# A change to a kernel

A Trainium2 kernel in raw Bass. Each change is traced through the code before it is run; then its result is given, and at the end why.

## The inputs

From the reference program:

~~~python
kernel_name = 'mk_gps_d2_gnn_r16_f355c3'
~~~

The reference program's inputs, by name, type and shape:

~~~text
x: float32 [625, 768]
src: int32 [10000]
dst: int32 [10000]
edge_type_3: int32 [10000]
node_type_3: int32 [625]
L0_gnn_node_emb: float32 [3, 128]
L0_gnn_w_rel1: float32 [3, 896, 896]
L0_gnn_w_root1: float32 [896, 896]
L0_gnn_b1: float32 [896]
L0_gnn_w_rel2: float32 [3, 896, 768]
L0_gnn_w_root2: float32 [896, 768]
L0_gnn_b2: float32 [768]
L0_gnn_w_rel3: float32 [3, 768, 768]
L0_gnn_w_root3: float32 [768, 768]
L0_gnn_b3: float32 [768]
L0_mix_W_qkv: float32 [768, 2304]
L0_mix_b_qkv: float32 [2304]
L0_mix_W_proj: float32 [768, 768]
L0_mix_b_proj: float32 [768]
L0_mix_random_features: float32 [256, 64]
L0_ffn_w_fc: float32 [192, 768]
L0_ffn_b_fc: float32 [192]
L0_ffn_w_proj: float32 [768, 192]
L0_ffn_b_proj: float32 [768]
L0_ffn_alpha_e: float32 [3]
L0_ffn_alpha_r: float32 [3]
L1_gnn_W: float32 [768, 768]
L1_gnn_b: float32 [768]
L1_mix_W_qkv: float32 [768, 2304]
L1_mix_W_proj: float32 [768, 768]
L1_mix_b_proj: float32 [768]
L1_mix_gamma: float32 [768]
L1_mix_beta: float32 [768]
L1_mix_random_features: float32 [256, 64]
L1_ffn_Wg_s: float32 [1, 768, 1536]
L1_ffn_Wu_s: float32 [1, 768, 1536]
L1_ffn_Wd_s: float32 [1, 1536, 768]
L1_ffn_Wg_r: float32 [8, 768, 1536]
L1_ffn_Wu_r: float32 [8, 768, 1536]
L1_ffn_Wd_r: float32 [8, 1536, 768]
L1_ffn_W_router: float32 [768, 8]
L1_ffn_expert_bias: float32 [8]
~~~

## The kernel

This version passes the check below. Parts that the changes do not touch are left out, as marked.

~~~python
from contextlib import ExitStack
import numpy as np
import concourse.bass as bass
from concourse import mybir
F32 = mybir.dt.float32
F32R = mybir.dt.float32r
BF16 = mybir.dt.bfloat16
F16 = mybir.dt.float16
I32 = mybir.dt.int32
U32 = mybir.dt.uint32
ALU = mybir.AluOpType
ACT = mybir.ActivationFunctionType
AX = mybir.AxisListType
P = 128
NODES = 625
TT = (NODES + P - 1) // P
TS = [min(P, NODES - P * t) for t in range(TT)]
ROWS = [(t, 0, P) for t in range(TT - 1)] + [(TT - 1, 0, 112), (TT - 1, 112, TS[TT - 1])]
HN = 314
# ... lines 20 to 29 left out
HEADS = 12
PAIRS = HEADS // 2
DH = 64
VW = 2 * DH + 2
MF = 256
H_FF = 192
HP = 96
# ... lines 37 to 72 left out
    for c0, c1, src in parts:
# ... lines 74 to 116 left out
    return [(c, min(256, d_out - c)) for c in range(0, d_out, 256)]
def rgcn_chunks(w_rel, w_root):
    d_in, d_out = w_root.shape
    sides, chunks = (w_rel[0], w_rel[1], w_rel[2], w_root), []
    for c, w in column_cuts(d_out):
        for group in (sides[0:2], sides[2:4]) if w == P else [(m,) for m in sides]:
            chunks.append((d_in // P, w * len(group),
                           [(w * i, w * (i + 1), weight_view(m)[:, :, c:c + w]) for i, m in enumerate(group)]))
    return chunks
def split_product(pe, out, lhs, rhs, first, last):
    for i, (a, b) in enumerate(((0, 0), (0, 1), (1, 0))):
        mm = pe.matmul(out, lhs[a], rhs[b], start=(first and i == 0), stop=(last and i == 2))
    return mm
def split_product_wide(pe, bank_pair, lhs, rhs, first, last):
    for i, (a, b) in enumerate(((0, 0), (0, 1), (1, 0))):
        for h in range(2):
            mm = pe.matmul(bank_pair[:, h, 0:HN], lhs[a], rhs(b, h),
                           start=(first and i == 0), stop=(last and i == 2))
    return mm
def halves(t):
    return t.rearrange("p (h n) -> p h n", h=2)
def feature_major(t):
    return t[:].rearrange("p t d -> p (t d)")[:, 0:KD * NT].rearrange("p (j n) -> p j n", n=NT)
def signals(k, phase, names):
    return {name: k.sem(f"{phase}_{name}") for name in names}
class Link:
    def __init__(self, eng, sem):
        self.eng, self.sem, self.n = eng, sem, 0
    def __call__(self, ins):
        self.n += 1
        ins.then_inc(self.sem, 1)
        self.eng.wait_ge(self.sem, self.n)
def norm_stats(dve, link, k, src, mean_var):
    for t in range(TT):
        ts = TS[t]
        for h in range(2):
            ins = dve.bn_stats(k.bn[0:ts, t, h, :], src[0:ts, t, h * 384:(h + 1) * 384])
        link(ins)
        dve.bn_aggr(mean_var[0:ts, t, :], k.bn[0:ts, t, :, :].rearrange("p h s -> p (h s)"))
def rsqrt_of_var(dve, link, k, s):
    link(dve.tensor_copy(k.ve[:, 0:1], k.mv[:, 0, 1:2]))
    link(dve.tensor_scalar(k.ve[:], k.mv[:, :, 1], EPS, None, ALU.add))
    rsqrt_of_ve(dve, link, k, s)
def rsqrt_of_ve(dve, link, k, s):
    dve.tensor_copy(k.tmp5[:], k.ve[:]).then_inc(s["var_ready"], 1)
    dve.wait_ge(s["root_ready"], 1)
    link(dve.reciprocal(k.rstd[:], k.root[:]))
    link(dve.tensor_tensor(k.tmp5[:], k.rstd[:], k.rstd[:], ALU.mult))
    link(dve.tensor_tensor(k.tmp5[:], k.tmp5[:], k.ve[:], ALU.mult))
    link(dve.tensor_scalar(k.tmp5[:], k.tmp5[:], -0.5, 1.5, ALU.mult, ALU.add))
    link(dve.tensor_tensor(k.rstd[:], k.rstd[:], k.tmp5[:], ALU.mult))
VALUE_LEADS = (0, 1, 2, 7, 3)
LEAD_CHUNKS = 4
def phase_attend(k, name, second, rf=None):
    FUNC = ACT.Exp if second else ACT.Relu
    KV_SCALE = 1.0 / MF if second else 1.0 / (DH * MF)
    with ExitStack() as ctx:
        k.begin(ctx)
        st = k.streams[name]
        vw, lo_at = (VW, DH + 2) if second else (P, DH)
        vt = k.sb(f"{name}_v", [P, TT, HEADS, vw], F32R)
        early = k.a[:].rearrange("p t d -> p (t d)")
        vf = early[:, 0:512].rearrange("p (a n) -> p a n", a=2)
        rff = early[:, 512:512 + MF]
        rfin = early[:, 1024:1024 + 2 * DH].rearrange("p (a d) -> p a d", a=2) if second else k.features_in
        qk = k.sb(f"{name}_qk", [P, 2, 2, NT], F32R)
        phik = k.sb(f"{name}_phik", [P, TT, 2, 512], F32R)
        phiq = k.sb(f"{name}_phiq", [P, 4, 2, NT], F32R)
        at_f = feature_major(k.a)
        kv = k.sb(f"{name}_kv", [P, 2, 4, P], F32R)
        kvf = k.sb(f"{name}_kvf", [P, 4, P], F32)
        kvt = k.sb(f"{name}_kvt", [P, 4, DH], F32)
        rf2 = k.sb(f"{name}_rf2", [P, 2, MF], F32R)
        by_value = None if second else k.sb(f"{name}_by_value", [P, 2, MF], F32)
        if second:
            scratch = k.x[:].rearrange("p t d -> p (t d)")
            pf = scratch[:, 0:2 * NT].rearrange("p (a n) -> p a n", a=2)
# ... lines 194 to 200 stand in the diff
        else:
            bv, bq, bp = k.v_bias, k.qk_bias, k.out_bias
        s = signals(k, name, (
            "saved", "rf_in", "chain", "ones_set", "rf_turned", "rf_bd", "rf_hi", "rf_ready", "kn_mm", "kn_f", "v_mm", "v_f", "v_hi",
            "v_lo", "qk_mm", "qk_hi", "qk_lo", "sq_hi", "sq_lo", "pk_mm", "pk_f", "pk_hi", "pk_lo",
            "pq_mm", "pq_f", "pq_hi", "pq_lo", "by_mm", "by_act", "by_dve", "kv_mm", "kv_part", "kv_f", "kv_hi", "kv_lo", "at_mm", "den_f", "num_f",
            "at_out"))
        st.freed.update({n: (s["v_mm"], TT * (c + 1)) for c, n in enumerate(V_CHUNK)})
        st.freed.update({n: (s["qk_mm"], 2 * (p + 1)) for p, n in enumerate(PAIR_CHUNK)})
        block = ctx.enter_context(k.nc.Block())
        KEYS, QUERIES = 1, 0
        qk_pair = {KEYS: k.pair[1], QUERIES: k.pair[2]}
        def qk_count(p, a):
            return 2 * p + (1 if a == KEYS else 2)
        def key_bank(t):
            return k.banks[6 + t % 2][0:TS[t], 0:512]
        def norm_bank():
            return k.banks[7]
        def query_pair(m):
            return k.pair[0] if m % 2 == 0 else k.pair[3]
        def kv_bank(hd):
            if not second:
                return k.pair[1][:, hd, MF:2 * MF].rearrange("p (e v) -> p e v", v=P)
            return k.pair[1][:, hd, 0:2 * VW].rearrange("p (e v) -> p e v", v=VW)
        def value_bank(i):
            return k.banks[VALUE_LEADS[i] if second and i < TT else i % 2]
        def own(hd):
            return slice(hd * DH, (hd + 1) * DH)
        def other(hd):
            return slice((1 - hd) * DH, (2 - hd) * DH)
        def num_pair(hd):
            return k.pair[0] if hd == 0 else k.pair[3 if second else 1]
        @block.sync
        def _(sp):
            if second:
                for t, r0, r1 in ROWS:
                    sp.dma_start(k.x_dram[t * P + r0:t * P + r1, :], k.x[r0:r1, t, :]).then_inc(s["saved"], 16)
            stream_loads(sp, st, LEAD_CHUNKS if second else RING_SLOTS)
        @block.gpsimd
# ... lines 240 to 254 stand in the diff
        @block.tensor
        def _(pe):
            def values(c):
                pe.wait_ge(*st.split(V_CHUNK[c]))
                wh = st.views(V_CHUNK[c])
                for t in range(TT):
                    i = c * TT + t
                    if second and i < TT - 1:
                        continue
                    if second and i == TT:
                        pe.wait_ge(s["v_lo"], 2)
                    elif second and i == TT + 1:
                        pe.wait_ge(s["v_lo"], 1)
                    elif i >= 2 and not (second and i < TT):
                        pe.wait_ge(s["v_lo"] if second else s["v_f"], i - 1)
                    for j in range(KD):
                        mm = split_product(pe, value_bank(i)[0:TS[t], 0:256],
                                           [k.xt[:, j, a, t * P:t * P + TS[t]] for a in range(2)],
                                           [w[:, j, :] for w in wh], j == 0, j == KD - 1)
                    mm.then_inc(s["v_mm"], 1)
            def project_unit(p, u):
                if p == PAIRS:
                    return
                a, j = (KEYS, QUERIES)[u // KD], u % KD
                n = PAIR_CHUNK[p]
                if u == 0:
                    pe.wait_ge(*st.split(n))
                    if p >= 2 and second:
                        pe.wait_ge(s["kv_f"], p - 1)
                    elif p >= 2:
                        pe.wait_ge(s["num_f"], 2 * (p - 2) + 1)
                mm = split_product_wide(pe, qk_pair[a], [w[:, j, a * P:(a + 1) * P] for w in st.views(n)],
                                        lambda b, h: k.xt[:, j, b, h * HN:(h + 1) * HN], j == 0, j == KD - 1)
                if j == KD - 1:
                    mm.then_inc(s["qk_mm"], 1)
            def key_norms(p):
                pe.wait_ge(s["sq_lo"], qk_count(p, KEYS))
                if p >= 1:
                    pe.wait_ge(s["pk_f"], TT * p)
                    pe.wait_ge(s["pq_hi"], 4 * p)
                    pe.wait_ge(s["den_f"], 2 * p - 1)
                    pe.wait_ge(s["num_f"], 2 * p - 1)
# ... lines 297 to 303 stand in the diff
                    key_norms(p)
                pe.wait_ge(s["qk_lo"], qk_count(p, KEYS))
                for t in range(TT):
                    i = p * TT + t
                    if i >= 2:
                        pe.wait_ge(s["pk_f"] if second else s["pk_lo"], i - 1)
                    if t < 2 and p >= 1 and not second:
                        pe.wait_ge(s["pq_lo"], 4 * p)
                    if second and t == 1:
                        pe.wait_ge(s["kn_f"], p + 1)
                    for hd in range(2):
                        out = key_bank(t)[:, hd * MF:(hd + 1) * MF]
                        for a in range(2):
                            mm = pe.matmul(out, qk[:, KEYS, hd, t * P:t * P + TS[t]], rf2[:, a, :],
                                           start=(a == 0), stop=(a == 1))
                    mm.then_inc(s["pk_mm"], 1)
                    project_unit(p + 1, t)
                project_unit(p + 1, TT)
            def features_q(p):
                for m in range(4):
                    i = p * 4 + m
                    if m == 0:
                        pe.wait_ge(s["qk_lo"], qk_count(p, QUERIES))
                        if p == 0:
                            pe.wait_ge(s["v_lo"], 3 * TT)
                        elif second:
                            pe.wait_ge(s["den_f"], 2 * p)
                            pe.wait_ge(s["num_f"], 2 * p)
                        else:
                            pe.wait_ge(s["num_f"], 2 * p)
                    if m == 1:
                        pe.wait_ge(s["pk_hi"] if second else s["pk_lo"], TT * (p + 1))
                    if m >= 2:
                        pe.wait_ge(s["pq_hi"] if second else s["pq_lo"], i - 1)
                    pair = query_pair(m)
                    hd, e = divmod(m, 2)
                    for a in range(2):
                        for h in range(2):
                            mm = pe.matmul(pair[:, h, 0:HN], rf2[:, a, e * P:(e + 1) * P],
                                           qk[:, QUERIES, hd, h * HN:(h + 1) * HN],
                                           start=(a == 0), stop=(a == 1 and not second))
# ... lines 345 to 354 stand in the diff
                    if second and m < 3:
                        project_unit(p + 1, KD + m)
                    elif m == 1:
                        for u in range(KD, KD + 3):
                            project_unit(p + 1, u)
            def lead_unit(u):
                if u == 0:
                    pe.wait_ge(*st.next.split(0))
                    pe.wait_ge(s["qk_lo"], qk_count(PAIRS - 1, QUERIES))
                    pe.wait_ge(s["sq_lo"], qk_count(PAIRS - 1, QUERIES))
                wh = st.next.views(0)
                for j in range(KD):
                    split_product(pe, k.banks[4 + u][0:TS[u], 0:256],
                                  [k.xt[:, j, a, u * P:u * P + TS[u]] for a in range(2)],
                                  [w[:, j, :] for w in wh], j == 0, j == KD - 1)
            def by_values(p):
                for hd in (1, 0):
                    for t in range(TT):
                        for a in range(2):
                            mm = pe.matmul(k.pair[1][:, hd, 0:MF], vt[0:TS[t], t, 2 * p + hd, :],
                                           phik[0:TS[t], t, a, hd * MF:(hd + 1) * MF], start=(t == 0 and a == 0),
                                           stop=(t == TT - 1 and a == 1))
                    mm.then_inc(s["by_mm"], 1)
            def turn_values(p, hd):
                if hd == 1:
                    pe.wait_ge(s["by_act"], p + 1)
                else:
                    pe.wait_ge(s["by_dve"], p + 1)
                for e in range(2):
                    mm = pe.transpose(kv_bank(hd)[:, e, :], by_value[:, hd, e * P:(e + 1) * P], k.ident[:])
                mm.then_inc(s["kv_mm"], 1)
            def keys_values(p):
                pe.wait_ge(s["pk_lo"], TT * (p + 1))
                if p + 1 < PAIRS:
                    pe.wait_ge(s["sq_hi"] if second else s["qk_lo"], qk_count(p + 1, KEYS))
                elif p >= 1:
                    pe.wait_ge(s["kv_f"] if second else s["num_f"], p if second else 2 * p - 1)
                if not second:
                    return by_values(p)
                for m in range(4):
                    hd, e = divmod(m, 2)
                    for t in range(TT):
                        for a in range(2):
                            mm = pe.matmul(kv_bank(hd)[:, e, :], phik[0:TS[t], t, a, m * P:(m + 1) * P],
                                           vt[0:TS[t], t, 2 * p + hd, :], start=(t == 0 and a == 0),
                                           stop=(t == TT - 1 and a == 1))
                mm.then_inc(s["kv_mm"], 1)
            def attend(p):
                pe.wait_ge(s["kv_lo"], p + 1 if second else 2 * p + 1)
                pe.wait_ge(s["pq_lo"], 4 * (p + 1))
                if not second:
                    pe.wait_ge(s["kv_f"], 2 * p + 2)
                for n, hd in enumerate((1, 0)):
                    if not second:
                        pe.wait_ge(s["kv_lo"], 2 * p + n + 1)
                    for m in (2 * hd, 2 * hd + 1):
                        if second:
                            mm = split_product_wide(pe, num_pair(hd), [kv[:, a, m, :] for a in range(2)],
                                                    lambda b, h: phiq[:, m, b, h * HN:(h + 1) * HN],
                                                    m == 2 * hd, m == 2 * hd + 1)
                            continue
                        for b in range(2):
                            for h in range(2):
                                mm = pe.matmul(num_pair(hd)[:, h, 0:HN], kv[:, 0, m, :], phiq[:, m, b, h * HN:(h + 1) * HN],
                                               start=(m == 2 * hd and b == 0), stop=(m == 2 * hd + 1 and b == 1))
                    mm.then_inc(s["at_mm"], 1)
            if second:
                pe.sem_inc(s["v_mm"], TT - 1)
            values(0)
            values(1)
            if second:
                pe.wait_ge(s["rf_in"], 16)
            for a in range(2):
                mm = pe.transpose(k.banks[7][0:DH, a * P:(a + 1) * P], rfin[:, a, :], k.ident[:])
            mm.then_inc(s["rf_turned"], 1)
            for u in range(2 * KD):
                project_unit(0, u)
            values(2)
            pe.wait_ge(s["rf_ready"], 1)
            for p in range(PAIRS):
                features_k(p)
                features_q(p)
                keys_values(p)
                if second:
                    for u in range(KD + 3, 2 * KD):
                        project_unit(p + 1, u)
                    if p == PAIRS - 1:
                        lead_unit(1)
                else:
                    turn_values(p, 1)
                    project_unit(p + 1, KD + 3)
                    turn_values(p, 0)
                    project_unit(p + 1, KD + 4)
                    project_unit(p + 1, KD + 5)
                attend(p)
        @block.scalar
        def _(act):
            if second:
                act.dma_start(rfin, rf.rearrange("(a p) d -> p a d", p=P)).then_inc(s["rf_in"], 16)
            def v_high(i):
                c, t = divmod(i, TT)
                dst = vt[0:TS[t], t, 4 * c:4 * c + 4, 0:DH]
                if second:
                    act.wait_ge(s["v_mm"], i + 1)
                    src = value_bank(i)[0:TS[t], 0:256]
                else:
                    act.wait_ge(s["v_f"], i + 1)
                    src = vf[0:TS[t], i % 2, :]
                act.activation(dst, src.rearrange("p (h d) -> p h d", d=DH), ACT.Copy).then_inc(s["v_hi"], 1)
            def qk_high(p, a, heads=(0, 1)):
                act.wait_ge(s["qk_mm"], qk_count(p, a))
                if p >= 1:
                    if a == KEYS:
                        act.wait_ge(s["pk_mm"], TT * p)
                    else:
                        act.wait_ge(s["pq_mm"], 4 * p)
                for hd in heads:
                    src, dst = qk_pair[a][own(hd), :, 0:HN], halves(qk[own(hd), a, hd, :])
                    if second:
                        ins = act.activation(dst, src, ACT.Copy)
                    else:
                        ins = act.activation(dst, src, ACT.Identity, bias=bq[own(hd), a * PAIRS + p:a * PAIRS + p + 1])
                    ins.then_inc(s["qk_hi"], 1)
            def squares(p, a):
                src = qk_pair[a][:, :, 0:HN]
                if p == 0:
                    act.wait_ge(s["saved"], 16 * len(ROWS))
                else:
# ... lines 483 to 489 stand in the diff
                v_high(i)
                if i % TT == TT - 1:
                    ring_high(act, st, 2 + i // TT)
            act.wait_ge(s["rf_bd"], 1)
            act.activation(rf2[:, 0, :], rff, ACT.Copy).then_inc(s["rf_hi"], 1)
            qk_high(0, KEYS)
            qk_high(0, QUERIES)
            if second:
                squares(0, KEYS)
                v_high(2 * TT)
                squares(0, QUERIES)
                v_high(2 * TT + 1)
                ring_high(act, st, 4)
            else:
                ring_high(act, st, 4)
                v_high(2 * TT)
                v_high(2 * TT + 1)
            for i in range(2 * TT + 2, 3 * TT):
                v_high(i)
            for p in range(PAIRS):
                for t in range(TT):
                    i = p * TT + t
                    act.wait_ge(s["pk_mm"], i + 1)
                    if p >= 1 and t == 0:
                        act.wait_ge(s["kv_mm"], p if second else 2 * p)
                    if second:
                        if t >= 2:
                            act.wait_ge(s["pk_lo"], i - 1)
                        elif p >= 1:
                            act.wait_ge(s["pq_lo"], 4 * p)
                        if t == 0:
                            act.wait_ge(s["kn_f"], p + 1)
                        for hd in range(2):
                            half = slice(hd * MF, (hd + 1) * MF)
                            ins = act.activation(pf[0:TS[t], t % 2, half], key_bank(t)[:, half], FUNC,
                                                 bias=key_norm[0:TS[t], 2 * t + hd:2 * t + hd + 1])
                        ins.then_inc(s["pk_f"], 1)
                        act.wait_ge(s["pk_f"], i + 1)
                        act.activation(phik[0:TS[t], t, 0, :], pf[0:TS[t], t % 2, 0:512], ACT.Copy).then_inc(s["pk_hi"], 1)
                    else:
                        act.activation(phik[0:TS[t], t, 0, :], key_bank(t), FUNC).then_inc(s["pk_hi"], 1)
                    if not second and p >= 1 and t in (1, 2):
                        qk_high(p, QUERIES, (t - 1,))
                if p + 1 < PAIRS:
                    qk_high(p + 1, KEYS, (0, 1) if second else (0,))
                for m in range(4):
                    i = p * 4 + m
                    src = query_pair(m)[:, :, 0:HN]
                    act.wait_ge(s["pq_mm"], i + 1)
                    if p >= 1 and m == 0:
                        act.wait_ge(s["at_mm"], 2 * p)
                    if second:
                        if m >= 2:
                            act.wait_ge(s["pq_lo"], i - 1)
                        else:
                            act.wait_ge(s["pk_lo"], TT * (p + 1))
                        act.activation(halves(pf[:, m % 2, :]), src, FUNC).then_inc(s["pq_f"], 1)
                    act.activation(halves(phiq[:, m, 0, :]), src, FUNC).then_inc(s["pq_hi"], 1)
                    if m == 0 and p + 1 < PAIRS and not second:
                        qk_high(p + 1, KEYS, (1,))
                    if m == 0 and p + 1 < PAIRS and second:
                        squares(p + 1, KEYS)
                    if m == 1 and not second and p + 5 <= len(st.chunks):
                        ring_high(act, st, p + 5)
                if second and p + 5 <= len(st.chunks):
                    ring_high(act, st, p + 5)
                if second:
                    act.wait_ge(s["kv_mm"], p + 1)
                    if p >= 1:
                        act.wait_ge(s["kv_f"], p)
                    for hd in range(2):
                        ins = act.activation(kvt[:, 2 * hd:2 * hd + 2, :], kv_bank(hd)[:, :, DH + 2:VW], ACT.Copy,
                                             scale=KV_SCALE)
                    ins.then_inc(s["kv_part"], 1)
                    act.wait_ge(s["kv_f"], p + 1)
                    act.activation(kv[:, 0, :, :], kvf[:], ACT.Copy).then_inc(s["kv_hi"], 1)
                else:
                    act.wait_ge(s["by_mm"], 2 * p + 1)
                    act.activation(by_value[:, 1, :], k.pair[1][:, 1, 0:MF], ACT.Copy).then_inc(s["by_act"], 1)
                    for n, hd in enumerate((1, 0)):
                        ms = slice(2 * hd, 2 * hd + 2)
                        act.wait_ge(s["kv_mm"], 2 * p + n + 1)
                        if p >= 1:
                            act.wait_ge(s["kv_f"], 2 * p)
                        act.activation(kvt[:, ms, :], kv_bank(hd)[:, :, DH:P], ACT.Copy, scale=KV_SCALE).then_inc(s["kv_part"], 1)
                        if n == 1:
                            continue
                        act.wait_ge(s["kv_f"], 2 * p + 1)
                        act.activation(kv[:, 0, ms, own(hd)], kvf[:, ms, own(hd)], ACT.Copy).then_inc(s["kv_hi"], 1)
                    act.wait_ge(s["kv_f"], 2 * p + 2)
                    act.activation(kv[:, 0, 0:2, own(0)], kvf[:, 0:2, own(0)], ACT.Copy).then_inc(s["kv_hi"], 1)
                if p + 1 < PAIRS and second:
                    qk_high(p + 1, QUERIES)
                if second:
                    if p >= 1:
                        act.wait_ge(s["at_out"], p)
                    for n, hd in enumerate((1, 0)):
                        act.wait_ge(s["at_mm"], 2 * p + n + 1)
                        act.activation(halves(den[own(hd), :]), num_pair(hd)[other(hd), :, 0:HN], ACT.Identity,
                                       bias=tiny[other(hd), 0:1]).then_inc(s["den_f"], 1)
                    if p + 1 < PAIRS:
                        squares(p + 1, QUERIES)
                else:
                    for n, hd in enumerate((1, 0)):
                        act.wait_ge(s["at_mm"], 2 * p + n + 1)
                        act.activation(halves(at_f[own(hd), p, :]), num_pair(hd)[other(hd), :, 0:HN], ACT.Copy)\
                            .then_inc(s["at_out"], 1)
        @block.vector
        def _(dve):
            link = Link(dve, s["chain"])
            if second:
                dve.memset(vt[:, :, :, DH + 1:DH + 2].bitcast(F32), 0.0)
                dve.memset(kvf[:], 0.0)
# ... lines 603 to 610 stand in the diff
                dst = vt[0:TS[t], t, 4 * c:4 * c + 4, lo_at:vw]
                hi = vt[0:TS[t], t, 4 * c:4 * c + 4, 0:DH].bitcast(F32)
                src = value_bank(i)[0:TS[t], 0:256] if second else vf[0:TS[t], i % 2, :]
                dve.wait_ge(s["v_hi"], i + 1)
                dve.tensor_tensor(dst, src.rearrange("p (h d) -> p h d", d=DH), hi, ALU.subtract).then_inc(s["v_lo"], 1)
            def values(c):
                for i in range(c * TT, (c + 1) * TT):
                    t = i - c * TT
                    if not second:
                        dve.wait_ge(s["v_mm"], i + 1)
                        if i >= 2:
                            dve.wait_ge(s["v_lo"], i - 1)
                        dve.tensor_tensor(vf[0:TS[t], i % 2, :], k.banks[i % 2][0:TS[t], 0:256],
                                          bv[0:TS[t], c * 256:(c + 1) * 256], ALU.add).then_inc(s["v_f"], 1)
                        if t >= 1:
                            v_low(i - 1)
                    else:
                        v_low(i)
                if not second:
                    v_low((c + 1) * TT - 1)
            def qk_low(p, a, heads=(0, 1)):
                for hd in heads:
                    dve.wait_ge(s["qk_hi"], 2 * qk_count(p, a) - 1 + hd)
                    src, hi = qk_pair[a][own(hd), :, 0:HN], halves(qk[own(hd), a, hd, :].bitcast(F32))
                    lo = halves(qk[other(hd), a, hd, :])
                    if second:
                        ins = dve.tensor_tensor(lo, src, hi, ALU.subtract)
                    else:
                        ins = dve.scalar_tensor_tensor(lo, src, bq[own(hd), a * PAIRS + p:a * PAIRS + p + 1], hi,
                                                       ALU.add, ALU.subtract)
                    if hd == 1:
                        ins.then_inc(s["qk_lo"], 1)
            def invert(q):
                quarter = den[:, q * (NT // 4):(q + 1) * (NT // 4)]
                return dve.reciprocal(quarter, quarter)
            def normalise(p):
                dve.wait_ge(s["num_f"], 2 * p + 2)
                dve.tensor_tensor(at_f[:, p, :], at_f[:, p, :], den, ALU.mult).then_inc(s["at_out"], 1)
            if not second:
                ring_low(dve, st, 1)
            values(0)
            ring_low(dve, st, 2)
            values(1)
            ring_low(dve, st, 3)
            dve.wait_ge(s["rf_turned"], 1)
            for hd in range(2):
                ins = dve.tensor_copy(rff[own(hd), :], k.banks[7][0:DH, 0:MF])
            ins.then_inc(s["rf_bd"], 1)
            dve.wait_ge(s["rf_bd"], 1)
            dve.wait_ge(s["rf_hi"], 1)
            dve.tensor_tensor(rf2[:, 1, :], rff, rf2[:, 0, :].bitcast(F32), ALU.subtract).then_inc(s["rf_ready"], 1)
            qk_low(0, KEYS)
            qk_low(0, QUERIES)
            if second:
                v_low(2 * TT)
                v_low(2 * TT + 1)
                ring_low(dve, st, 4)
                for i in range(2 * TT + 2, 3 * TT):
                    v_low(i)
            else:
                ring_low(dve, st, 4)
                values(2)
            for p in range(PAIRS):
                if second:
                    dve.wait_ge(s["kn_mm"], p + 1)
                    if p >= 1:
                        dve.wait_ge(s["pk_f"], TT * p)
                    dve.tensor_copy(key_norm[:, 0:2 * TT - 2], norm_bank()[:, 0:2 * TT - 2])
                    dve.tensor_copy(key_norm[0:TS[TT - 1], 2 * TT - 2:2 * TT], norm_bank()[0:TS[TT - 1], 2 * TT - 2:2 * TT])\
                        .then_inc(s["kn_f"], 1)
                for t in range(TT):
                    dve.wait_ge(s["pk_hi"], p * TT + t + 1)
                    hi = phik[0:TS[t], t, 0, :].bitcast(F32)
                    if second:
                        ins = dve.tensor_tensor(phik[0:TS[t], t, 1, :], pf[0:TS[t], t % 2, 0:512], hi, ALU.subtract)
                    else:
                        ins = dve.scalar_tensor_tensor(phik[0:TS[t], t, 1, :], key_bank(t), 0.0, hi, ALU.max, ALU.subtract)
                    ins.then_inc(s["pk_lo"], 1)
# ... lines 689 to 692 left out
                    if not second and p >= 1 and t in (1, 2):
                        qk_low(p, QUERIES, (t - 1,))
                if p + 1 < PAIRS:
                    qk_low(p + 1, KEYS, (0, 1) if second else (0,))
                for m in range(4):
# ... lines 698 to 705 left out
                    else:
                        ins = dve.scalar_tensor_tensor(halves(phiq[:, m, 1, :]), query_pair(m)[:, :, 0:HN], 0.0, halves(hi),
                                                       ALU.max, ALU.subtract)
                    ins.then_inc(s["pq_lo"], 1)
                    if m == 0 and p + 1 < PAIRS and not second:
                        qk_low(p + 1, KEYS, (1,))
# ... lines 712 to 715 left out
                if second:
# ... lines 717 to 720 left out
                    for hd in range(2):
                        ms = slice(2 * hd, 2 * hd + 2)
                        dve.scalar_tensor_tensor(kvf[:, ms, own(hd)], kv_bank(hd)[:, :, 0:DH], KV_SCALE, kvt[:, ms, :],
                                                 ALU.mult, ALU.add)
                        ins = dve.tensor_scalar(kvf[:, ms, other(hd)], kv_bank(hd)[:, :, DH:DH + 1].broadcast_to([P, 2, DH]),
# ... lines 726 to 729 left out
                else:
                    dve.wait_ge(s["by_mm"], 2 * p + 2)
                    dve.tensor_copy(by_value[:, 0, :], k.pair[1][:, 0, 0:MF]).then_inc(s["by_dve"], 1)
                    for n, hd in enumerate((1, 0)):
# ... lines 734 to 738 left out
                        dve.scalar_tensor_tensor(kvf[:, ms, own(hd)], kv_bank(hd)[:, :, 0:DH], KV_SCALE, kvt[:, ms, :],
                                                 ALU.mult, ALU.add).then_inc(s["kv_f"], 1)
                        dve.wait_ge(s["kv_hi"], 2 * p + n + 1)
                        dve.tensor_tensor(kv[:, 0, ms, other(hd)], kvf[:, ms, own(hd)],
                                          kv[:, 0, ms, own(hd)].bitcast(F32), ALU.subtract).then_inc(s["kv_lo"], 1)
                    if p < TT:
                        dve.tensor_tensor(k.x[0:TS[p], p, :], k.x[0:TS[p], p, :], bp[0:TS[p], :], ALU.add)
                if p + 1 < PAIRS and second:
                    qk_low(p + 1, QUERIES)
                for n, hd in enumerate((1, 0) if not second else ()):
                    at_part = halves(at_f[own(hd), p, :])
                    dve.wait_ge(s["at_out"], 2 * p + n + 1)
                    dve.tensor_tensor(at_part, num_pair(hd)[own(hd), :, 0:HN], at_part, ALU.add).then_inc(s["num_f"], 1)
                if second:
                    for n, hd in enumerate((1, 0)):
                        dve.wait_ge(s["at_mm"], 2 * p + n + 1)
                        dve.tensor_copy(halves(at_f[own(hd), p, :]), num_pair(hd)[own(hd), :, 0:HN]).then_inc(s["num_f"], 1)
# ... lines 756 to 763 left out
def phase_project(k, name, src, dst, edge_type, node_emb, node_type):
    flat = k.psum[:].rearrange("p b n -> p (b n)")
    with ExitStack() as ctx:
        k.begin(ctx)
        st = k.streams[name]
        at = k.gnn[:, RELS * TT * NT:(RELS * TT + 2 * KD) * NT].rearrange("p (j a n) -> p j a n", j=KD, a=2)
# ... lines 770 to 781 left out
        own = k.sb("own_type", [P, 1], F32)
# ... lines 783 to 827 left out
        def _(pool):
            k.clear_last(pool)
            pool.iota(own[:], [[0, 1]], base=0, channel_multiplier=1,
# ... lines 831 to 834 left out
        def _(pe):
            def check():
                pe.wait_ge(s["ones_r"], 1)
                pe.wait_ge(s["decoded"], TT)
                for r in range(RELS):
                    for u in range(TT):
                        for h in range(2):
                            pe.matmul(k.pair[0][:, h, 0:HN], k.ones[:], k.C[:, r, u, h * HN:(h + 1) * HN],
# ... lines 843 to 891 left out
            for t in range(TT):
                for h in range(2):
                    mm = pe.matmul(k.pair[2][:, h, 0:HN], k.ones[:], k.C[:, 0, t, h * HN:(h + 1) * HN],
# ... lines 895 to 923 left out
        def _(dve):
# ... lines 925 to 953 left out
            def type_rows():
                dve.wait_ge(s["own_made"], 1)
                for g in range(1, 4):
                    rows = slice(32 * g, 32 * (g + 1))
                    ins = dve.tensor_scalar(own[rows, :], own[rows, :], -32.0 * g, None, ALU.add)
# ... lines 959 to 961 left out
                dve.tensor_scalar(k.kind_rows[:, 0:NODES], type_f, own[:, 0:1], None, ALU.is_equal)
# ... lines 963 to 980 left out
            def steps_to_take():
# ... lines 982 to 984 left out
                link(dve.tensor_reduce(b, k.pair[0][:, :, 0:HN], AX.XY, ALU.add))
# ... lines 986 to 1047 left out
    pieces, seen = [], set()
# ... lines 1049 to 1299 left out
def phase_rgcn(k, name, h_in, h_out, d_in, d_out, bias, layer, led=0):
# ... lines 1301 to 1304 left out
    with ExitStack() as ctx:
# ... lines 1306 to 1330 left out
        begins, seen = {}, set()
# ... lines 1332 to 1361 left out
        def _(pe):
            def sum_counts(r):
                if r == 2:
                    pe.wait_ge(s["sum_read"], 2)
                for t in range(TT):
                    for h in range(2):
                        mm = pe.matmul(k.pair[2 + r % 2][:, h, 0:HN], k.ones[:], k.C[:, r, t, h * HN:(h + 1) * HN],
# ... lines 1369 to 1381 left out
            for job in jobs:
# ... lines 1383 to 1406 left out
                for m in range(cuts[c][1] // P):
                    i = g_at[c, r] + m
                    pair = k.pair[2 + i % 2]
# ... lines 1410 to 1413 left out
                    if kind == "G":
                        v, col = y_of[c, r]
                        pe.wait_ge(s["y_lo"], TT * (v + 1))
                        for t in range(TT):
                            for a in range(2):
                                for h in range(2):
                                    mm = pe.matmul(pair[:, h, 0:HN], y[0:TS[t], v % 2, t, a, col + m * P:col + (m + 1) * P],
                                                   k.C[0:TS[t], r, t, h * HN:(h + 1) * HN],
                                                   start=(t == 0 and a == 0), stop=(t == TT - 1 and a == 1))
                    else:
# ... lines 1424 to 1426 left out
                        for j in range(full):
                            mm = split_product_wide(pe, pair, [v[:, j, :] for v in wh],
                                                    lambda b_, h: h_in(j)[:, b_, h * HN:(h + 1) * HN], j == 0, j == kt - 1)
                        if layer == 0:
                            pe.wait_ge(s["ew_lo"], n + 1)
                            for h in range(2):
                                mm = pe.matmul(pair[:, h, 0:HN], ew[0:TYPE_ROWS, n % 2, cols],
# ... lines 1434 to 1478 left out
        def _(dve):
            link = Link(dve, s["chain"])
            def inverse(r, h):
                if r >= 1:
                    dve.wait_ge(s["sum_mm"], r)
                sums = k.pair[2 + r % 2][:, h, 0:HN]
# ... lines 1485 to 1500 left out
            for job in jobs:
# ... lines 1502 to 1519 left out
                for m in range(ms):
                    i = g_at[c, r] + m
                    src = k.pair[2 + i % 2][:, :, 0:HN]
                    sum_ = acc[:, m, :]
                    dve.wait_ge(s["g_mm"], i + 1)
                    if kind == "G" and r == 0:
                        if c > 0:
                            dve.wait_ge(s["h_lo"], 2 * (c - 1) + m + 1)
                        dve.tensor_tensor(halves(sum_), src, halves(k.inv[:, r, :]), ALU.mult).then_inc(s["g_read"], 1)
                        dve.wait_ge(s["g_read"], i + 1)
                    elif kind == "G":
                        dve.tensor_tensor(halves(part), src, halves(k.inv[:, r, :]), ALU.mult).then_inc(s["g_read"], 1)
                        dve.wait_ge(s["g_read"], i + 1)
                        link(dve.tensor_tensor(sum_, sum_, part, ALU.add))
                    else:
                        dve.wait_ge(s["small"], 16)
                        dve.scalar_tensor_tensor(halves(sum_), src, b[:, 2 * c + m:2 * c + m + 1], halves(sum_),
# ... lines 1537 to 1552 left out
        mm = pe.transpose(banks[j // 4][:, (j % 4) * P:(j % 4) * P + TS[t]], src[0:TS[t], j * P:(j + 1) * P],
                          k.ident[0:TS[t], 0:TS[t]])
# ... lines 1555 to 1557 left out
        src = bank[:, 0:(j1 - j0) * P].rearrange("p (j n) -> p j n", n=P)[:, :, 0:TS[t]]
        ins = act.activation(k.xt[:, j0:j1, 0, t * P:t * P + TS[t]], src, ACT.Copy)
# ... lines 1560 to 1562 left out
        src = bank[:, 0:(j1 - j0) * P].rearrange("p (j n) -> p j n", n=P)[:, :, 0:TS[t]]
        at = slice(t * P, t * P + TS[t])
        ins = dve.tensor_tensor(k.xt[:, j0:j1, 1, at], src, k.xt[:, j0:j1, 0, at].bitcast(F32), ALU.subtract)
# ... lines 1566 to 1587 left out
def phase_last_layer_ffn(k, name, h_in, bias, w_fc, b_fc, w_proj, b_proj, alpha_e, alpha_r, led):
# ... lines 1589 to 1592 left out
    with ExitStack() as ctx:
# ... lines 1594 to 1623 left out
        sq, hf, th = [[plain[0:HP, starts[u] + i * (c1 - c0):starts[u] + (i + 1) * (c1 - c0)]
# ... lines 1625 to 1832 left out
        def _(act):
# ... lines 1834 to 1856 left out
            def hidden_in(u):
# ... lines 1858 to 1860 left out
                act.activation(sq[u], src, ACT.Square, bias=bf[:, g:g + 1]).then_inc(s["h_f"], 1)
                act.activation(hf[u], src, ACT.Identity, bias=bf[:, g:g + 1]).then_inc(s["h_f"], 1)
            def tanh(u):
                c0, c1, g = UNITS_H[u]
                act.wait_ge(s["g_in"], u + 1)
                act.activation(th[u], sq[u], ACT.Tanh, scale=GELU_C).then_inc(s["g_tanh"], 1)
# ... lines 1867 to 1937 left out
        def _(dve):
# ... lines 1939 to 2011 left out
            def cubic(u):
                c0, c1, g = UNITS_H[u]
                dve.wait_ge(s["h_f"], 2 * u + 2)
                link(dve.tensor_scalar(sq[u], sq[u], 0.044715, 1.0, ALU.mult, ALU.add))
                dve.tensor_tensor(sq[u], sq[u], hf[u], ALU.mult).then_inc(s["g_in"], 1)
# ... lines 2017 to 2152 left out
        at = k.sb(f"{name}_at", [P, KD, 2, NT], F32R)
# ... lines 2154 to 2452 left out
def phase_router_shared(k, name, wg, wu, wd, routed):
# ... lines 2454 to 2456 left out
    with ExitStack() as ctx:
# ... lines 2458 to 2485 left out
        before = k.sb(f"{name}_before", [P, 2, EXPERTS + 1], F32)
# ... lines 2487 to 2493 left out
        at = k.sb(f"{name}_at", [P, TT, 2], F32)
# ... lines 2495 to 2517 left out
        router_bank, rank_bank, logit_pair = k.banks[6], k.banks[7], k.pair[3][0:EXPERTS, :, :]
        def gate_pair(f):
            return k.pair[2 * f % 3]
        def up_pair(f):
            return k.pair[(2 * f + 1) % 3]
# ... lines 2523 to 2565 left out
        def _(pe):
# ... lines 2567 to 2598 left out
            def gate_up(f):
# ... lines 2600 to 2602 left out
                for g, pair in ((0, gate_pair(f)), (1, up_pair(f))):
# ... lines 2604 to 2610 left out
                    for j in range(KD):
                        mm = split_product_wide(pe, pair, [v[:, j, m * P:(m + 1) * P] for v in wh],
# ... lines 2613 to 2670 left out
        def _(act):
# ... lines 2672 to 2674 left out
            act.activation(halves(turned[:]), logit_pair[:, :, 0:HN], ACT.Identity, bias=k.router_b[:, 0:1]).then_inc(s["logits_out"], 1)
# ... lines 2676 to 2680 left out
            for f in range(FT):
# ... lines 2682 to 2684 left out
                act.activation(halves(act_g[:, f % 2, :]), gate_pair(f)[:, :, 0:HN], ACT.Silu).then_inc(s["silu"], 1)
# ... lines 2686 to 2704 left out
        def _(dve):
# ... lines 2706 to 2847 left out
            for f in range(FT):
# ... lines 2849 to 2854 left out
                dve.tensor_tensor(halves(hf[:, f % 2, :]), up_pair(f)[:, :, 0:HN],
                                  halves(act_g[:, f % 2, :]), ALU.mult).then_inc(s["hf"], 1)
# ... lines 2857 to 2903 left out
    src = routed_chunk(weights, i)
    at = i % RAWS
# ... lines 2906 to 2910 left out
def phase_routed_experts(k, name, routed, shared):
    with ExitStack() as ctx:
# ... lines 2913 to 2950 left out
        GATE_S, UP_S, H_S, X_S, Y_S = k.banks[1], k.banks[3], k.banks[7], k.banks[3], k.pair[0]
# ... lines 2952 to 3399 left out
def phase_shared_last(k, name, wg, wu, wd, out):
    SPL = 3
    CH = 6
    with ExitStack() as ctx:
# ... lines 3404 to 3406 left out
        after, between = RING * CH_ELEMS + SPL * WE_MOE, SPL * WE_MOE
# ... lines 3408 to 3415 left out
        src = shared_sources(wg, wu, wd, 1)
# ... lines 3417 to 3422 left out
        def gate_pair(f):
            return k.pair[2 * f % 3]
        def up_pair(f):
            return k.pair[(2 * f + 1) % 3]
# ... lines 3427 to 3449 left out
        def _(pe):
            def views(i):
                return [w[:, i % SPL, :].rearrange("p (k c) -> p k c", c=GC) for w in (whi, wlo)]
            def gate_up(f):
# ... lines 3454 to 3456 left out
                for g, pair in ((0, gate_pair(f)), (1, up_pair(f))):
# ... lines 3458 to 3462 left out
                    for j in range(KD):
                        mm = split_product_wide(pe, pair, [v[:, j, m * P:(m + 1) * P] for v in wh],
# ... lines 3465 to 3499 left out
        def _(act):
# ... lines 3501 to 3507 left out
            for f in range(FT):
# ... lines 3509 to 3511 left out
                act.activation(halves(act_g[:, f % 2, :]), gate_pair(f)[:, :, 0:HN], ACT.Silu).then_inc(s["silu"], 1)
# ... lines 3513 to 3520 left out
        def _(dve):
# ... lines 3522 to 3527 left out
            for f in range(FT):
# ... lines 3529 to 3532 left out
                dve.tensor_tensor(halves(hf[:, f % 2, :]), up_pair(f)[:, :, 0:HN],
                                  halves(act_g[:, f % 2, :]), ALU.mult).then_inc(s["hf"], 1)
# ... lines 3535 to 3586 left out
    def sb(self, name, shape, dt):
        return self.inner.enter_context(self.nc.sbuf_tensor(name, shape, dt))
# ... lines 3589 to 3598 left out
def build(nc, I, out):
    with ExitStack() as ctx:
# ... lines 3601 to 3605 left out
        k.pair = [psum[:, 2 * b:2 * b + 2, :] for b in range(4)]
# ... lines 3607 to 3610 left out
        k.one = k.sb("one", [P, 1], F32)
# ... lines 3612 to 3637 left out
        for st, after in zip(in_order, in_order[1:]):
# ... lines 3639 to 3642 left out
        with ExitStack() as small_ctx:
# ... lines 3644 to 3646 left out
            k.qk_bias = k.sb("qk_bias", [P, 2 * PAIRS], F32)
# ... lines 3648 to 3674 left out
~~~

## The check

Each version is built for the chip and then run in the instruction-level simulator with its race detector on. The run must end, and the outputs must be finite and agree with the reference within bounds. A version can fail by a data race, a semaphore race, a deadlock, NaN or inf, wrong values, a read of memory that it has not written, or a refusal by the build. The simulator fills memory that was never written with NaN and refuses most reads of bytes that still belong to an earlier tile. The race detector takes semaphore waits and drains, with what follows from them, as order. Queue order serves between TensorE's matmuls and transposes, except in the row-tile case below; on another engine it does not order a compute instruction's write after an earlier compute instruction's read, whatever the distance. It also counts as data races, when nothing orders them, two engines on one PSUM bank and 32-partition quadrant, reads included; two matmuls from different row tiles of one tiling mode into one bank and quadrant; and two Pool instructions in which different Q7 cores both read or both write the same 16 partitions, the cores being counted from each operand's start partition. A wait on an engine's compute instruction covers its earlier compute instructions. Most reads of SBUF or PSUM bytes last written under another tensor's name are refused, padding included.

## Change 1, to the kernel above

~~~diff
--- before.py
+++ after.py
@@ -194,7 +194,8 @@
             sqf = scratch[:, 2 * NT:4 * NT].rearrange("p (a n) -> p a n", a=2)
             den = scratch[:, 4 * NT:5 * NT]
             sq = k.sb(f"{name}_sq", [P, 2, 2, NT], F32R)
-            nh = k.sb(f"{name}_nh", [P, 512], F32R)
+            nh = k.sb(f"{name}_nh", [P, 2], F32R)
+            minus_half = k.sb(f"{name}_minus_half", [P, P], F32R)
             key_norm = k.sb(f"{name}_key_norm", [P, 2 * TT], F32)
             tiny = k.sb(f"{name}_tiny", [P, 1], F32)
             k.x_dram = k.nc.dram_tensor("x_dram", (NODES, D), F32).ap()
@@ -240,15 +241,18 @@
         def _(pool):
             k.clear_last(pool)
             def square_low(p):
-                for a in (KEYS, QUERIES):
-                    pool.wait_ge(s["sq_hi"], qk_count(p, a))
-                    if p >= 1:
-                        if a == KEYS:
-                            pool.wait_ge(s["pk_mm"], TT * p)
-                        else:
-                            pool.wait_ge(s["pq_mm"], 4 * p)
-                    pool.tensor_tensor(sq[:, a, 1, :], sqf[:, a, :], sq[:, a, 0, :].bitcast(F32), ALU.subtract)\
-                        .then_inc(s["sq_lo"], 1)
+                pool.wait_ge(s["sq_hi"], qk_count(p, KEYS))
+                if p >= 1:
+                    pool.wait_ge(s["pk_mm"], TT * p)
+                pool.tensor_tensor(sq[:, KEYS, 1, :], sqf[:, KEYS, :], sq[:, KEYS, 0, :].bitcast(F32), ALU.subtract)\
+                    .then_inc(s["sq_lo"], 1)
+                pool.wait_ge(s["sq_hi"], qk_count(p, QUERIES))
+                if p >= 1:
+                    pool.wait_ge(s["pq_mm"], 4 * p)
+                for hd in range(2):
+                    ins = pool.tensor_tensor(sq[other(hd), QUERIES, hd, :], sqf[own(hd), QUERIES, :],
+                                             sq[own(hd), QUERIES, hd, :].bitcast(F32), ALU.subtract)
+                ins.then_inc(s["sq_lo"], 1)
             if second:
                 for p in range(PAIRS):
                     square_low(p)
@@ -297,7 +301,7 @@
                 for t in range(TT):
                     for a in range(2):
                         mm = pe.matmul(norm_bank()[0:TS[t], 2 * t:2 * t + 2], sq[:, KEYS, a, t * P:t * P + TS[t]],
-                                       nh[:, MF - 1:MF + 1], start=(a == 0), stop=(a == 1))
+                                       nh[:], start=(a == 0), stop=(a == 1))
                 mm.then_inc(s["kn_mm"], 1)
             def features_k(p):
                 if second:
@@ -345,10 +349,9 @@
                     if second:
                         if m == 0:
                             pe.wait_ge(s["sq_lo"], qk_count(p, QUERIES))
-                        for a in range(2):
-                            for h in range(2):
-                                mm = pe.matmul(pair[:, h, 0:HN], nh[:, m * P:(m + 1) * P],
-                                               sq[:, QUERIES, a, h * HN:(h + 1) * HN], start=False, stop=(a == 1))
+                        for h in range(2):
+                            mm = pe.matmul(pair[:, h, 0:HN], minus_half[:], sq[:, QUERIES, hd, h * HN:(h + 1) * HN],
+                                           start=False, stop=True)
                     mm.then_inc(s["pq_mm"], 1)
                     if second and p == PAIRS - 1 and m == 1:
                         lead_unit(0)
@@ -483,7 +486,12 @@
                     act.wait_ge(s["sq_lo"], qk_count(p - 1, a))
                 act.wait_ge(s["qk_lo"], qk_count(p, a))
                 act.activation(halves(sqf[:, a, :]), src, ACT.Square)
-                act.activation(halves(sq[:, a, 0, :]), src, ACT.Square).then_inc(s["sq_hi"], 1)
+                if a == KEYS:
+                    act.activation(halves(sq[:, a, 0, :]), src, ACT.Square).then_inc(s["sq_hi"], 1)
+                    return
+                for hd in range(2):
+                    ins = act.activation(halves(sq[own(hd), a, hd, :]), qk_pair[a][own(hd), :, 0:HN], ACT.Square)
+                ins.then_inc(s["sq_hi"], 1)
             if not second:
                 ring_high(act, st, 1)
             for i in range(2 * TT):
@@ -603,8 +611,9 @@
                 dve.memset(tiny[:], 1e-6)
                 dve.memset(nh[:].bitcast(F32), 0.0)
                 link(dve.memset(vt[:, :, :, DH:DH + 1].bitcast(F32), 1.0))
+                dve.memset(minus_half[:].bitcast(F32), -0.5)
                 for hd in range(2):
-                    ins = dve.memset(nh[own(hd), hd * MF:(hd + 1) * MF].bitcast(F32), -0.5)
+                    ins = dve.memset(nh[own(hd), hd:hd + 1].bitcast(F32), -0.5)
                 link(ins)
             def v_low(i):
                 c, t = divmod(i, TT)
~~~

### Trace

1. The hunks, in order.
- Allocation: `nh` shrinks from `[P, 512]` to `[P, 2]`; a new `minus_half` `[P, P]` F32R is added.
- Pool `square_low`: the KEYS part is as before. The QUERIES part becomes two `tensor_tensor` instructions, `sq[other(hd), QUERIES, hd, :] = sqf[own(hd), QUERIES, :] - sq[own(hd), QUERIES, hd, :]`, with one `sq_lo` increment on the second.
- PE `key_norms`: the moving operand `nh[:, MF - 1:MF + 1]` becomes `nh[:]`; bank 7.
- PE `features_q`: four norm matmuls per `m` become two, with `minus_half[:]` stationary and `sq[:, QUERIES, hd, ...]` moving; `query_pair(m)`.
- ScalarE `squares`: for QUERIES, two 64-partition Squares into `sq[own(hd), a, hd, :]`, with one `sq_hi` increment on the second.
- VectorE set-up: a memset of `minus_half` to -0.5, and `nh[own(hd), hd:hd + 1]` set to -0.5.

2. Space. `nh` drops from 2048 to 8 bytes per partition and `minus_half` adds 512, so the phase needs about 1.5 KiB less.

3. Key norms. The old columns 255 and 256 held -0.5 on partitions 0-63 and on partitions 64-127 respectively, zero elsewhere. The new column 0 holds -0.5 on `own(0)` = 0-63 and column 1 on `own(1)` = 64-127. The operand has the same two columns, now starting at element 0. The zero fill `dve.memset(nh[:]..., 0.0)` is ordered before the -0.5 writes by `link(dve.memset(vt[:, :, :, DH:DH + 1]...))`, a wait that covers earlier VectorE instructions.

4. Who writes `minus_half` before its first read? The memset precedes the `nh` memsets, and `link(ins)` makes VectorE wait for all of them. VectorE later increments `rf_ready`, and PE runs `pe.wait_ge(s["rf_ready"], 1)` before `features_k(0)` and `features_q(0)`. All 128 x 128 elements are written under the name `minus_half`, and that wait chain closes the read.

5. Query norm values. For `hd = 0`, ScalarE writes the high part of q² for head 0 into `sq[0:64, QUERIES, 0, :]` and Pool writes the low part into `sq[64:128, QUERIES, 0, :]`. For `hd = 1` the high part goes to `sq[64:128, QUERIES, 1, :]` and the low part to `sq[0:64, QUERIES, 1, :]`. A matmul with -0.5 everywhere sums all 128 partitions of slot `hd`, which is -0.5 times (high + low) over that head's 64 dimensions, on each of 128 output partitions. The old form summed slot 0 and slot 1 over `own(hd)`, with `nh[:, m * P:(m + 1) * P]` selecting head `m // 2`. The new code takes `hd, e = divmod(m, 2)`, so m = 0, 1 use slot 0 and m = 2, 3 slot 1. The sums agree. Columns 0:314 and 314:628 are written through `halves` by ScalarE and through `:` by Pool, so both halves read are written.

6. PSUM flags. Each bank `pair[:, h]` gets `start=True` at `a == 0`, one accumulate at `a == 1` with `stop` false when `second`, then the norm matmul with `start=False, stop=True`. Each bank holds one group, and the bits set by the first matmul make the norm add.

7. Semaphore counts. `sq_hi` and `sq_lo` still rise once per (p, a): KEYS gives 2p+1, QUERIES 2p+2. For p = 0 the values are 1, 2; for p = 2 they are 5, 6; for p = 5 they are 11, 12. No wait was removed: the Pool waits on `sq_hi`, `pk_mm` (5p) and `pq_mm` (4p) reappear in the same order. `pq_mm` still rides on the last matmul of each m. No new cycle forms and each semaphore keeps one incrementing engine.

8. ScalarE rewriting `sq` for pair p against earlier readers. It now writes into slot 1 as well (partitions 64-127), which PE read in `features_q(p - 1)`. Is that ordered? `squares(p + 1, QUERIES)` is issued after `act.wait_ge(s["at_mm"], 2 * p + n + 1)`, and `attend(p)` follows `features_q(p)` on PE, so the wait covers those matmuls. Pool's reads of pair p-1 are closed by `act.wait_ge(s["sq_lo"], qk_count(p - 1, a))`; for p = 3 that is 6, carried by the second Pool instruction and covering the first. The PSUM reads of `qk_pair[QUERIES]` stay behind `qk_lo`, and the `sq_hi` increment on the last Square covers the `sqf` Square and the `hd = 0` Square.

9. Pool rewriting slot 0 on partitions 64-127. PE's reads of pair p-1 end at `pq_mm` = 4p, which Pool waits for. PE's read for pair p waits on `sq_lo` ≥ 2p+2 at m = 0. Both directions are closed by semaphores.

10. Operand legality on Pool. Both inputs start on the same partition (0 for `hd = 0`, 64 for `hd = 1`), so the build's comparison of input start partitions is met. The output starts on the other half. Every start is 0 or 64 and all operands are in SBUF. Whether the build accepts a GpSimd output shifted by 64 partitions, the Trainium skill does not say; that stays open as a possible refusal.

11. Neighbours on Pool at p = 0: the KEYS instruction K, then Q0 (`hd = 0`), then Q1 (`hd = 1`). Cores are counted from each operand's start partition, 16 partitions to a core.
- K reads partitions 0-127 with cores 0-7 and writes 0-127 with cores 0-7; partitions 64-79 belong to core 4.
- Q0 reads 0-63 with cores 0-3 and writes 64-127 with cores 0-3.
- Q1 reads 64-127 with cores 0-3 and writes 0-63 with cores 0-3.

12. Q0 against Q1. They read disjoint partitions, write disjoint partitions, and touch different slots of `sq`. This pair is clean without a wait.

13. K against Q0 and Q1. K writes partitions 64-79 through core 4 and Q0 writes partitions 64-79 through core 0. K reads 64-79 through core 4 and Q1 reads them through core 0. That is the pattern the check counts as a race unless something orders the instructions. The Trainium skill, GPSIMD Engine Reference, warns that consecutive Pool instructions are no barrier between Q7 cores, so queue order does not help.

14. Does a wait order K before Q0? The only wait at p = 0 is `pool.wait_ge(s["sq_hi"], qk_count(0, QUERIES))` = 2, raised by ScalarE in `squares(0, QUERIES)`. ScalarE's waits up to there are `saved`, `qk_lo` ≥ 2, `v_mm`, `rf_bd`, `qk_mm` and those of `ring_high`, whose lines are left out. `sq_lo` is awaited in `squares` only for p ≥ 1. PE's first wait on `sq_lo` is in `key_norms(0)`, after `values(2)` and both projections, so `v_mm` ≥ 11 and `qk_mm` ≥ 2 carry no knowledge of K. VectorE's `qk_low(0, ·)` waits only on `qk_hi`. No printed line makes K complete before Q0 starts.

15. Later trips. For p ≥ 1, `squares(p, QUERIES)` follows `at_mm` ≥ 2p, which precedes `key_norms(p)`, and `pq_mm` ≥ 4p belongs to pair p-1. K of pair p is again unordered with Q0 and Q1, for p = 1 through 5. The reverse pair at p = 1, Q1 of pair 0 against K of pair 1, is closed: `squares(1, KEYS)` follows `pq_mm` ≥ 1, which follows `sq_lo` ≥ 2.

16. Weighing. Values, flags, counts and cross-engine orders close. A build refusal of the shifted Pool output would come first but rests on no printed rule. The unordered pair K and Q0 at p = 0 of the second attention phase meets the stated Pool rule on every schedule, provided the rule applies by partition and not only to shared bytes, as its wording reads. The forecast is a data race reported there.

Verdict before the run: it fails with a data race (chance of passing: 24 in 100).

### Result

The version failed with a data race.

~~~text
RaceCondition: Serialization hazard (Pool instruction with Q7 core 4 writing SBUF partitions 64-79 then Pool instruction with Q7 core 0 writing SBUF partitions 64-79): the earlier instruction is Pool instruction #26 and engine Pool is only synchronized with Pool instructions through #25 when the current instruction issues; two Q7 cores both reading, or both writing, the same 16 SBUF partitions at the same time can corrupt data and hang the Pool engine (seen on trn2 hardware). Make the Pool engine wait for the earlier instruction's completion before it issues the current one.
Earlier instruction:
I-11465 :  PL TensorTensor wait:S[m1_sq_hi]>=1 out=[dt.float32r@m1_sq_set+1884:[[2512, 128], [1, 628]]] in=[dt.float32@x_sb_set+1884:[[3840, 128], [1, 628]], dt.float32@m1_sq_set+1256:[[2512, 128], [1, 628]]] op=AluOpType.subtract  update:S[m1_sq_lo]++1
Current instruction:
I-11467 :  PL TensorTensor wait:S[m1_sq_hi]>=2 out=[dt.float32r@m1_sq_set+160768:[[2512, 64], [1, 628]]] in=[dt.float32@x_sb_set+1256:[[3840, 64], [1, 628]], dt.float32@m1_sq_set:[[2512, 64], [1, 628]]] op=AluOpType.subtract 
~~~

## Trying a fix

Steps 13 and 14 found this: #26, core 4, is the KEYS instruction (`m1_sq_hi` >= 1), and the current one, core 0, is the `hd = 0` instruction (>= 2), both writing partitions 64-79. Pool must wait for its own `sq_lo` at `qk_count(p, KEYS)` in every pair.

~~~diff
--- before.py
+++ after.py
@@ -247,4 +247,5 @@
                 pool.tensor_tensor(sq[:, KEYS, 1, :], sqf[:, KEYS, :], sq[:, KEYS, 0, :].bitcast(F32), ALU.subtract)\
                     .then_inc(s["sq_lo"], 1)
+                pool.wait_ge(s["sq_lo"], qk_count(p, KEYS))
                 pool.wait_ge(s["sq_hi"], qk_count(p, QUERIES))
                 if p >= 1:
~~~

The KEYS instruction of pair p raises `sq_lo` to 2p + 1, so the wait is met by it alone and orders both query instructions behind it. It adds no increment and cannot deadlock, since that instruction is already issued. The two query instructions use cores 0-3 on disjoint partitions, and the next KEYS instruction follows `pq_mm` of 4p + 1, hence `sq_lo` of 2p + 2. A fault hidden behind the first remains the main risk. Chance of passing: 90 in 100.

The patched version passed the check.

The run confirms that the one added wait leaves no race that the check sees; the patched version was not run on a chip. The patch cures the fault by making the keys subtraction complete before the query subtractions issue. It gives up only their overlap on Pool and keeps every part of the change. The same wait covers the later pairs, where a race without it was never run. No other printed place needs it.

## Why change 1 failed

The deciding rule is the check's and the message's: two Q7 cores that both write, or both read, the same 16 partitions need a completion wait or an explicit drain between their instructions, even where the bytes differ, as here. The Trainium skill, GPSIMD Engine Reference, agrees that consecutive Pool instructions are no barrier. The message reports possible corruption and a Pool hang on trn2. Before the change each subtraction spanned 128 partitions from 0, so each core kept its own partitions.

The trace in hindsight. The forecast was right, and steps 13 and 14 decided it. Step 14 rested partly on the left-out waits of `ring_high`; the message confirms that none orders the pair. The result settles step 10 (the build accepts the shifted Pool output) and step 16's proviso (the rule applies by partition, with disjoint bytes). Step 12's "clean without a wait" holds under the check: the patched version has no wait between the two query subtractions and passed. So does step 15's closed order from the last query subtraction to the next keys subtraction, which got no new wait. The unordered pairs of step 15 for p = 1 through 5 were not reached before the patch ordered them.

To carry over. When a change gives a Pool instruction an operand with another start partition than its Pool neighbours, count the Q7 cores from each operand's start. Where different cores read, or write, the same 16 partitions, look for a wait that follows the earlier instruction's completion, such as one on its own semaphore, even when the bytes are disjoint.
